# A change to a kernel

A Trainium2 kernel in Tile. Each change is traced through the code before it is run; then its result is given, and at the end why.

## The reference

~~~python
import numpy as np
import jax
import jax.numpy as jnp
def _softmax(x, axis=-1):
    return jax.nn.softmax(x, axis=axis)
def _gelu(x):
    return jax.nn.gelu(x, approximate=True)
def _silu(x):
    return jax.nn.silu(x)
def _sigmoid(x):
    return jax.nn.sigmoid(x)
def _layernorm(x, axis=-1, eps=1e-05):
    m = jnp.mean(x, axis=axis, keepdims=True)
    v = jnp.var(x, axis=axis, keepdims=True)
    return (x - m) / jnp.sqrt(v + eps)
def _scatter_add(tgt, idx, src, axis=0):
    return tgt.at[idx].add(src)
def _segment_sum(src, seg, n):
    return jax.ops.segment_sum(src, seg, n)
kernel_name = 'mk_xattn_seq_d1_seqx_r2_d3dc25'
def setup_inputs(seed: int=0):
    np.random.seed(seed)
    _w = jnp.asarray
    def _rec_inputs():
        import jax
        import jax.numpy as jnp
        _rk = jax.random.key(seed)
        x = -0.0003929 + 0.9999 * jax.random.normal(jax.random.fold_in(_rk, 1), (8, 512, 1024), jnp.float32)
        _lenS = 512 - jax.random.randint(jax.random.fold_in(_rk, 7), (8,), 0, max(1, 512 // 4) + 1, jnp.int32)
        _lenS2 = 512 - jax.random.randint(jax.random.fold_in(_rk, 8), (8,), 0, max(1, 512 // 4) + 1, jnp.int32)
        _ctx_2048P = jax.random.normal(jax.random.fold_in(_rk, 11), (8, 16, 1024), jnp.float32)
        _ctx_2048c = jax.random.dirichlet(jax.random.fold_in(_rk, 511), 0.3 * jnp.ones((16,), jnp.float32), (8, 512))
        _ctx_2048t = jnp.einsum('bsk,bkd->bsd', _ctx_2048c, _ctx_2048P)
        _ctx_2048t = _ctx_2048t * jax.lax.rsqrt(jnp.mean(jnp.square(_ctx_2048t)) + 1e-12) * 0.953939
        ctx_2048 = 2.81802e-05 + 1.00001 * (_ctx_2048t + 0.3 * jax.random.normal(jax.random.fold_in(_rk, 611), (8, 512, 1024), jnp.float32))
        return (x, ctx_2048)
    x, ctx_2048 = _rec_inputs()
    def _L0_xattn_setup():
        import jax, jax.numpy as jnp
        import numpy as np
        B, C1, C2, N = (8, 512, 512, 1024)
        D = C2 // 8
        key = jax.random.key(seed)
        ks = jax.random.split(key, 8)
        s1 = 1.0 / np.sqrt(C1)
        s2 = 1.0 / np.sqrt(C2)
        return {'x1': jax.random.normal(ks[0], (B, C1, N), jnp.float32), 'x2': jax.random.normal(ks[1], (B, C2, N), jnp.float32), 'Wq': jax.random.uniform(ks[2], (D, C1), jnp.float32, -s1, s1), 'bq': jax.random.uniform(ks[3], (D,), jnp.float32, -s1, s1), 'Wk': jax.random.uniform(ks[4], (D, C2), jnp.float32, -s2, s2), 'bk': jax.random.uniform(ks[5], (D,), jnp.float32, -s2, s2), 'Wv': jax.random.uniform(ks[6], (C1, C2), jnp.float32, -s2, s2), 'bv': jax.random.uniform(ks[7], (C1,), jnp.float32, -s2, s2)}
    _L0_xattn_all = _L0_xattn_setup()
    _L0_xattn_in = {k: v for k, v in _L0_xattn_all.items() if k in ('Wq', 'bq', 'Wk', 'bk', 'Wv', 'bv')}
    del _L0_xattn_all
    return {'x': x, 'ctx_2048': ctx_2048, 'L0_xattn_Wq': _L0_xattn_in['Wq'], 'L0_xattn_bq': _L0_xattn_in['bq'], 'L0_xattn_Wk': _L0_xattn_in['Wk'], 'L0_xattn_bk': _L0_xattn_in['bk'], 'L0_xattn_Wv': _L0_xattn_in['Wv'], 'L0_xattn_bv': _L0_xattn_in['bv']}
def reference(x, ctx_2048, L0_xattn_Wq, L0_xattn_bq, L0_xattn_Wk, L0_xattn_bk, L0_xattn_Wv, L0_xattn_bv):
    import jax
    import jax.numpy as jnp
    def _L0_xattn_ref(x1, x2, Wq, bq, Wk, bk, Wv, bv):
        import jax, jax.numpy as jnp
        import numpy as np
        B, C1, C2, N = (8, 512, 512, 1024)
        D = C2 // 8
        q = jnp.einsum('bcn,dc->bnd', x1, Wq) + bq
        k = jnp.einsum('bcn,dc->bdn', x2, Wk) + bk[:, None]
        v = jnp.einsum('bcn,dc->bdn', x2, Wv) + bv[:, None]
        attn = jax.nn.softmax(jnp.einsum('bnd,bdm->bnm', q, k), axis=2)
        attn_out = jnp.einsum('bcm,bnm->bcn', v, attn)
        return attn_out + x1
    x = _L0_xattn_ref(x, ctx_2048, L0_xattn_Wq, L0_xattn_bq, L0_xattn_Wk, L0_xattn_bk, L0_xattn_Wv, L0_xattn_bv)
    return x
_drawn_inputs = setup_inputs
def setup_inputs(seed=0):
    import zlib
    import numpy as np
    out = dict(_drawn_inputs(seed))
    spreads = {}
    factors = {'L0_xattn_bq': 2.746, 'L0_xattn_bk': 8.0}
    for name, (base, spread) in spreads.items():
        noise = np.random.default_rng([zlib.crc32(name.encode()), seed]).standard_normal(out[name].shape)
        drawn = base * np.exp(spread * noise) if base else spread * noise
        out[name] = jnp.asarray(drawn.astype(out[name].dtype))
    for name, factor in factors.items():
        out[name] = (out[name] * factor).astype(out[name].dtype)
    return out
~~~

## The kernel

This version passes the check below. Parts that the changes do not touch are left out, as marked.

~~~python
from contextlib import ExitStack
import concourse.bass as bass
import concourse.tile as tile
from concourse import mybir
from concourse.bass import ts
from concourse.bass_isa import ReduceOp
from concourse._compat import with_exitstack
F32 = mybir.dt.float32
AF = mybir.ActivationFunctionType
ALU = mybir.AluOpType
@with_exitstack
def kernel_body(
# ... lines 13 to 22 left out
):
    nc = tc.nc
    P = 128
    B, C, N = x1.shape
    D = 64
    CT = C // P
    H = 512
    MH = N // P // 2
# ... lines 31 to 33 left out
    sb = ctx.enter_context(tc.tile_pool(name="sb", bufs=1))
# ... lines 35 to 101 left out
    def copied_s4(s):
        s.a["S4"] = sb.tile([P, MH, C // 2], F32, tag="aS4", name=f"aS4_{s.b}")
        nc.scalar.mul(s.a["S4"], s.a["S2"], -1.0)
    def add_s4(s):
        nc.gpsimd.dma_start(s.a["S4"], x2T[s.b, 0, 1], accum_op=ALU.add)
# ... lines 107 to 109 left out
    def end_s1(s):
        nc.gpsimd.dma_start(s.a["S1"], x2T[s.b, 1, 0], accum_op=ALU.add)
# ... lines 112 to 117 left out
    def add_11(s, k):
        nc.gpsimd.dma_start(s.a[k], x2T[s.b, 0, 0], accum_op=ALU.add)
# ... lines 120 to 150 left out
    def scores(s, h, i, bank=None, parts=(slice(0, 512),)):
        if i == 0:
            s.e[h] = sb.tile([P, 2, MH, H], F32, tag=f"e{h}", name=f"e_{s.b}_{h}")
        e = s.e[h]
        name = f"{s.b}_{h}_{i}"
        ps = [
            ps_a.tile([P, H], F32, tag=f"{bank}{g}", name=f"ps_s{bank}{g}_{name}")
            if bank else ps_s.tile([P, H], F32, tag="s", name=f"ps_s{g}_{name}")
            for g in range(2)
        ]
        def score(n):
            for g, r in ((0, lo), (1, hi)):
                nc.tensor.matmul(
                    ps[g][:, n], s.k[r, ts(i, P)], s.q[r, ts(h, H)][:, n], start=True, stop=True
                )
        for n in parts:
            score(n)
        def copy(*halves):
            for g in halves or range(2):
                nc.scalar.copy(e[:, g, i, :], ps[g])
        copy.ps, copy.score = ps, score
        return copy
    def fold(s, h, i, kind, op):
        e = s.e[h]
        if i == 1:
            tag = "r" if (kind, s.b, h) == ("sum", 0, 0) else "fold"
            s.mx[h] = sb.tile([P, 2, H], F32, tag=tag, name=f"{kind}_{s.b}_{h}")
        f = s.mx[h]
        nc.vector.tensor_tensor(f, e[:, :, 0, :] if i == 1 else f, e[:, :, i, :], op)
    def folds(s, h, kind, op, to=MH):
        for i in range(1, to):
            fold(s, h, i, kind, op)
# ... lines 183 to 186 left out
    def highest(s, h, halves=True):
        if halves:
            fold_halves(s, h, ALU.max)
        s.top[h] = sb.tile([P, H], F32, tag="top", name=f"top_{s.b}_{h}", bufs=2)
        nc.gpsimd.partition_all_reduce(s.top[h], s.mx[h][:, 0, :], P, ReduceOp.max)
# ... lines 192 to 194 left out
    def total_0(s):
        s.mx[0] = f = sb.tile([P, 2, H], F32, tag="fold", name=f"sum_{s.b}_0")
        x, y = (s.inner[i, "m"].rearrange("q z k (p f) -> q z k p f", p=D) for i in (1, 2))
# ... lines 198 to 205 left out
    def sum_1(s):
        t = s.t["T3"]
        s.mx[1] = sb.tile([P, 2, H], F32, tag="fold", name=f"sum_{s.b}_1")
        nc.vector.tensor_tensor(s.mx[1], t[:, 0:2, :], t[:, 2:4, :], ALU.add)
        fold_halves(s, 1, ALU.add)
    def total_1(s):
        sum_1(s)
        reduce_total(s, 1)
# ... lines 214 to 225 left out
            nc.vector.tensor_tensor(few[:, 0, :], few[:, 0, :], few[:, 1, :], ALU.add)
            to = row.rearrange("o (z p f) -> (o p) z f", z=2, p=D)
        nc.vector.reciprocal(few, few)
        nc.gpsimd.dma_start(to, few)
    def spread(s, h):
        s.rden[h] = s.den[h]
        queue = nc.sync if s.b >= B - 2 else nc.gpsimd
        queue.dma_start(s.rden[h], s.row[h].broadcast_to([P, H]))
    def shares(s, h):
        invert(s, h)
        spread(s, h)
    def first_exponentials(s, g, i):
        e = s.e[0][:, g, i, :]
        nc.vector.tensor_tensor(e, e, s.top[0], ALU.subtract)
        nc.scalar.activation(e, e, AF.Exp)
    def lower(s, h, i):
        e = s.e[h][:, :, i, :]
        top = s.top[h].unsqueeze(1).to_broadcast([P, 2, H])
        nc.vector.tensor_tensor(e, e, top, ALU.subtract)
    def turn_top(s):
        nc.scalar.mul(s.top[0], s.top[0], -1.0)
    def lower_late(s):
        top = s.top[0].unsqueeze(1).to_broadcast([P, 2, H])
        nc.gpsimd.dma_start(s.e[0][:, :, 3, :], top, accum_op=ALU.add)
    def copy_22(s, j):
        if j == 0:
            s.y["22"] = sb.tile([P, 2, H], F32, tag="y22", name=f"y22_{s.b}")
        nc.scalar.copy(s.y["22"][:, j, :], s.bank["a", j])
    def lowers(s, h, of, to):
        for i in range(of, to):
            lower(s, h, i)
            yield
    def exponential(s, h, i):
        e = s.e[h][:, :, i, :]
        nc.scalar.activation(e, e, AF.Exp)
    def exponentials(s, h, i):
        lower(s, h, i)
        exponential(s, h, i)
    def right_sums(t, k):
        x, y, op = {
            "T1": ("12", "11", ALU.subtract),
            "T2": ("T1", "22", ALU.add),
            "T3": ("22", "12", ALU.add),
            "T2 of T3": ("T3", "11", ALU.subtract),
        }[k]
        nc.vector.tensor_tensor(t[k[:2]], t[x], t[y], op)
    def open_t(s):
# ... lines 273 to 276 left out
        s.t["T3"] = s.t["12"]
# ... lines 278 to 283 left out
    def add_t4(s):
        t4 = s.t["T4"]
        for i in (0, 2):
            nc.gpsimd.dma_start(t4[:, i : i + 2, :], s.t["T2"][:, i : i + 2, :], accum_op=ALU.add)
    def begin_t1(s, i):
        nc.scalar.mul(s.t["T1"][:, i : i + 2, :], s.t["22"][:, i : i + 2, :], -1.0)
    def end_t1(s):
        for i in (0, 2):
            nc.gpsimd.dma_start(
                s.t["T1"][:, i : i + 2, :], s.t["T2"][:, i : i + 2, :], accum_op=ALU.add
            )
    def sum_t3(s, i):
        t3 = s.t["T3"][:, i : i + 2, :]
        nc.gpsimd.dma_start(t3, s.t["22"][:, i : i + 2, :], accum_op=ALU.add)
    def copy_u6(s, j):
        if j == 0:
            s.tmp[6] = sb.tile([P, 2, H], F32, tag="u6", name=f"uy6_{s.b}")
# ... lines 301 to 307 stand in the diff
        for k, i in order if s.b == 0 else sorted(order):
            right_sums({n: v[:, i : i + 2, :] for n, v in s.t.items()}, k)
    def half_sums(s, part, *ks):
        for k in ks:
            right_sums({n: v[:, part, :] for n, v in s.t.items()}, k)
    def parts_6(s, k0):
        def part(j, k):
            nc.tensor.matmul(
                s.bank["a", j], s.a["S2"][:, k, ts(j, P)], s.t["T2"][:, k, :], start=False, stop=False, skip_group_check=True
            )
        if k0 == 0:
# ... lines 319 to 322 left out
        s.tmp[6] = sb.tile([P, 2, H], F32, tag="u6", name=f"uy6_{s.b}")
        for j in range(2):
            for k in (k0, k0 + 1):
                part(j, k)
            nc.scalar.copy(s.tmp[6][:, j, :], s.bank["a", j])
# ... lines 328 to 339 left out
    def sum_y(s, k):
        y = s.y
        if k == "T2":
            for n in ("T1", "T2", "T4"):
                y[n] = sb.tile([P, 2, H], F32, tag=f"y{n}", name=f"y{n}_{s.b}")
            nc.vector.tensor_tensor(y["T2"], y["11"], y["T3"], ALU.add)
        else:
            nc.vector.tensor_tensor(y[k], y["22" if k == "T1" else "21"], y["T2"], ALU.subtract)
# ... lines 348 to 351 left out
    MULT = {
# ... lines 353 to 355 left out
        7: ("S3", "T3", "c", True),
        5: ("S1", "T1", "a", False),
        3: ("S4", "22", "a", False),
        4: ("22", "T4", "c", False),
    }
    def o_bank(s, bank):
        return {"a": "c", "c": "a"}[bank] if s.b == B - 1 else bank
    def multiply(s, stage, i, left, right, n_k, hook=None, rows=range(2)):
# ... lines 364 to 369 left out
        for j in rows:
# ... lines 371 to 384 left out
            if i in (1, 6, 5):
                if j == 0:
                    s.tmp[i] = sb.tile([P, 2, H], F32, tag=f"u{i}", name=f"u{stage}{i}_{s.b}")
                nc.scalar.copy(s.tmp[i][:, j, :], ps)
# ... lines 389 to 399 left out
    LEFT = (
        ("S3", "11", "21", ALU.subtract),
        ("S2", "S3", "22", ALU.subtract),
        ("S1", "21", "22", ALU.add),
        ("S4", "12", "S2", ALU.add),
    )
    def weave(*streams):
        streams = list(streams)
        while streams:
            for stream in list(streams):
                if next(stream, "end") == "end":
                    streams.remove(stream)
# ... lines 412 to 418 left out
    LEFT_SUM = (
        ("S3", "21", "11", ALU.subtract),
        ("S2", "22", "S3", ALU.subtract),
        ("S1", "21", "22", ALU.subtract),
        ("S4", "12", "S2", ALU.subtract),
    )
    def left_stream(s, i, x, tag):
        v = {f"{p + 1}{q + 1}": x[:, ts(q, MH // 2), ts(p, P)] for p in range(2) for q in range(2)}
        sums = sb.tile([P, 4, MH // 2, P], F32, tag=tag, name=f"aI{i}_{s.b}")
        s.inner[i] = v
        for z, (k, x, y, op) in enumerate(LEFT_SUM if i in (1, 2) else LEFT):
            v[k] = sums[:, z]
            nc.vector.tensor_tensor(v[k], v[x], v[y], op)
            yield
    def inner_left(s, i, x, tag):
        weave(left_stream(s, i, x, tag))
    def right_stream(s, i, x, *tags):
        half = x.shape[1] // 2
        v = {f"{q + 1}{r + 1}": x[:, ts(q, half), ts(r, H // 2)] for q in range(2) for r in range(2)}
        last = 4 // len(tags)
        shape = [P, last, half, H // 2]
# ... lines 440 to 442 left out
        if i in (1, 2):
            for z, k in enumerate(("T1", "T2", "T4", "T3")):
                v[k] = sums[z // last][:, z % last]
            s.inner[i, "t"], s.inner[i, "m"] = v, sums[-1][:, last - 2 : last]
            sums_t = (
                ("T1", "12", "11", ALU.subtract),
                ("T3", "22", "12", ALU.add),
# ... lines 450 to 467 left out
    def inner_right(s, i, x, *tags):
        weave(right_stream(s, i, x, *tags))
# ... lines 470 to 499 left out
    def multiply_573(s):
        s.inner["o7"], s.inner["o3"] = inner_w["o7"], inner_w["o3"]
        a = [ps_a.tile([P, H], F32, tag=f"a{j}", name=f"ps_oa{j}_{s.b}_7") for j in range(2)]
        chain, third = inner_parts(s, "o7")
# ... lines 504 to 506 left out
        v = sb.tile([P, H], F32, tag="top", name=f"vo73_{s.b}", bufs=2)
# ... lines 508 to 530 left out
        for x in ORDER573:
# ... lines 532 to 546 left out
            elif x[0] == 4:
                part, k = divmod(x[1], 2)
                if x[1] == 2:
                    s.bank["last"] = last = ps_a.tile([P, H], F32, tag="c0", name="ps_last")
# ... lines 551 to 582 left out
    def copy_o6(s):
        s.tmp[6] = sb.tile([P, 2, H], F32, tag="u6", name=f"uo6_{s.b}")
# ... lines 585 to 590 left out
    def multiply_all_573(s, hook):
# ... lines 592 to 594 left out
        v = sb.tile([P, H], F32, tag="top", name=f"vo73_{s.b}", bufs=2)
# ... lines 596 to 600 left out
        chain, third = inner_parts(s, "o7")
# ... lines 602 to 605 left out
        u5 = s.tmp[5] = sb.tile([P, 2, H], F32, tag="u5", name=f"uo5_{s.b}")
        steps = {
            (7, 1): (chain, True, [c0[:, left]]),
            (7, 7): (third, False, [v7]),
            (7, 6): (chain, False, [c1[:, left]]),
            (7, 2): (c0[:, left], False, []),
            (7, 5): (chain, False, [c0[:, right], c1[:, right]]),
# ... lines 613 to 633 left out
        def complete(b1, v):
            b = b1.rearrange("p (a n) -> p a n", a=2)
            nc.vector.tensor_tensor(b, b, v.unsqueeze(1).to_broadcast([P, 2, H // 2]), ALU.add)
        s.complete = lambda: complete(c1, v7), lambda: complete(u3[:, 1, :], v3)
    def multiply_57(s, hook):
        s.inner["o7"] = inner_w["o7"]
        on, fresh = o_bank(s, "a"), o_bank(s, "c")
        bank = [ps_a.tile([P, H], F32, tag=f"{fresh}{j}", name=f"ps_o{fresh}{j}_{s.b}_7") for j in range(2)]
        s.bank[fresh, 0], s.bank[fresh, 1] = b0, b1 = bank
        chain, third = inner_parts(s, "o7")
        if s.one:
            v = sb.tile([P, H], F32, tag="top", name=f"vo7_{s.b}", bufs=2)[:, left]
        else:
            v = sb.tile([P, 2, H], F32, tag="aI3", name=f"vo7_{s.b}")[:, 0, left]
        s.tmp[5] = sb.tile([P, 2, H], F32, tag="u5", name=f"uo5_{s.b}")
        def plain(i, j, *ks):
            ps, (ka, kb) = s.bank[on, j], (("S1", "T1"), ("S4", "22"))[i == 3]
# ... lines 651 to 659 left out
            if i == 5 and 1 in ks:
                nc.scalar.copy(s.tmp[5][:, j, :], ps)
        plain(5, 0, 0, 1)
        inner_product(s, "o7", 1, chain, True, b0[:, left])
        inner_product(s, "o7", 7, third, True, v)
        hook(0)
        plain(5, 1, 0)
        inner_product(s, "o7", 6, chain, False, b1[:, left])
        hook(1)
        inner_product(s, "o7", 2, b0[:, left], False)
        plain(5, 1, 1)
        inner_product(s, "o7", 5, chain, False, b0[:, right])
        inner_product(s, "o7", 4, b1[:, left], False)
        nc.scalar.copy(b1[:, right], chain)
        plain(3, 0, 0)
        inner_product(s, "o7", 3, b0[:, right], False)
        plain(3, 0, 1)
        plain(3, 1, 0, 1)
        def complete():
            b = b1.rearrange("p (a n) -> p a n", a=2)
            nc.vector.tensor_tensor(b, b, v.unsqueeze(1).to_broadcast([P, 2, H // 2]), ALU.add)
        return complete
    def multiply_seeded(s, i, v_tag, hooks={}, bank=None):
        bank = bank or MULT[i][2]
        def fresh(j):
            s.bank[bank, j] = ps = ps_a.tile(
                [P, H], F32, tag=f"{bank}{j}", name=f"ps_y{bank}{j}_{s.b}_{i}"
            )
            return ps
        b0 = fresh(0)
        if s.six and i == 2:
            chain = ps_s.tile([P, H], F32, tag="s", name=f"ps_i{i}chain_{s.b}")[:, left]
            third = s.third
        else:
            chain, third = s.parts if s.six and i == 6 else inner_parts(s, i)
        if s.six and i == 1:
            s.third = third
            v = s.v1 = sb.tile([P, H // 2], F32, tag="v1", name=f"v1_{s.b}")
        elif v_tag == "top" or s.b == B - 1 and v_tag == "r":
            v = sb.tile([P, H], F32, tag="top", name=f"v{i}_{s.b}", bufs=2)[:, left]
        else:
            v = sb.tile([P, 2, H], F32, tag=v_tag, name=f"v{i}_{s.b}")[:, 0, left]
        seeded = s.six and i in (2, 6, 5)
        if seeded and i == 5:
            nc.scalar.copy(third, s.v6)
        def step(z, ps, opens, out=None, of=None):
            inner_product(s, i, z, ps, opens)
            if out is not None:
                nc.scalar.copy(out, of)
            if z in hooks:
                hooks[z]()
        step(1, chain, True, b0[:, left], chain)
        step(7, third, not seeded, v, third)
        if s.six and i == 6:
            s.v6 = v
        b1 = fresh(1)
        step(6, chain, False, b1[:, left], chain)
        step(2, b0[:, left], False)
        step(5, chain, False, b0[:, right], chain)
        step(4, b1[:, left], False, b1[:, right], chain)
        step(3, b0[:, right], False)
        def complete(b1=b1):
            b = b1.rearrange("p (a n) -> p a n", a=2)
            nc.vector.tensor_tensor(b, b, v.unsqueeze(1).to_broadcast([P, 2, H // 2]), ALU.add)
        return complete
# ... lines 725 to 727 left out
    ORDER41 = (
        (4, 1), ("o1", 7), ("o1", 1), (4, 7), (4, 6), ("o1", 6), (4, 2),
        ("o1", 2), ("o1", 4), ("o1", 5), (4, 5), ("o1", 3), (4, 4), (4, 3),
    )
    ORDER41_6 = (
        (4, 1), (4, 7), (4, 6), (4, 2, 0), ("o1", 7), ("o1", 1), (4, 2, 1), (4, 5, 0),
        ("o1", 6), ("o1", 2), (4, 5, 1), ("o1", 4), ("o1", 5), (4, 4), ("o1", 3), (4, 3),
    )
    ORDER41_7 = (
        (4, 1), (4, 7), ("o1", 7), ("o1", 1), (4, 6), ("o1", 6), ("o1", 2),
        (4, 2), (4, 5), ("o1", 4), ("o1", 5), (4, 4), ("o1", 3), (4, 3),
    )
    ORDER41_3 = (
        *ORDER41[:-2], (4, 4), ("o6", 1), (4, 3), ("o6", 6), ("o6", 7), ("o6", 2), ("o6", 4), ("o6", 5),
    )
    def multiply_41(s, hook=None):
        s.inner["o1"] = inner_w["o1"]
# ... lines 745 to 751 stand in the diff
            s.inner["o6"] = inner_w["o6"]
        to, grow = "ac" if last else "ca"
        c, a = (
            [ps_a.tile([P, H], F32, tag=f"{k}{j}", name=f"ps_o{k}{j}_{s.b}_1") for j in range(2)] for k in (to, grow)
        )
        a0, a1 = ([x[:, left], x[:, right]] for x in a)
        for j in range(2):
            s.bank["four", j], s.bank[to, j], s.bank[grow, j] = (four0, four1)[j], c[j], a[j]
        if last:
            v = sb.tile([P, H], F32, tag="top", name=f"v41_{s.b}", bufs=2)
        else:
            v = sb.tile([P, 2, H], F32, tag="r", name=f"v41_{s.b}")[:, 0]
        v4, v1, copy = v[:, left], v[:, right], nc.scalar.copy
        c0, c1, f0, f1 = ([x[:, left], x[:, right]] for x in (*c, four0, four1))
        if last:
# ... lines 767 to 773 stand in the diff
        else:
            chain, third = inner[0][:, left], inner[1][:, left]
            seeded = s.six and s.b < B - 2
            if seeded:
                nc.scalar.mul(third, s.v6, -1.0)
            steps = {
                (4, 1): (chain, True, [(f0[0], chain)]),
                (4, 7): (third, not seeded, [(v4, third)]),
                (4, 5): (chain, False, [(f0[1], chain)]),
                (4, 4): (f1[0], False, [(f1[1], chain)]),
            }
        steps |= {
            (4, 6): (chain, False, [(f1[0], chain)]),
            (4, 2): (f0[0], False, []),
            (4, 3): (f0[1], False, []),
            ("o1", 7): (c1[1], True, []),
            ("o1", 1): (c1[0], False, [(c0[0], c1[0]), (v1, c1[1])]),
            ("o1", 6): (c1[0], False, [(c1[1], c1[0])]),
            ("o1", 2): (c0[0], False, []),
            ("o1", 4): (c1[0], False, []),
            ("o1", 5): (c1[1], False, [(c0[1], c1[1])]),
            ("o1", 3): (c0[1], False, []),
        }
        def complete(b1, v):
            b = b1.rearrange("p (a n) -> p a n", a=2)
# ... lines 799 to 804 left out
        order = (ORDER41_6, ORDER41_7)[s.b - B + 2] if s.b >= B - 2 else ORDER41_3 if s.three else ORDER41
        for i, z, *ks in order:
# ... lines 807 to 813 left out
            elif (i, z) == ("o6", 7):
                s.third = third_6 = ps_s.tile([P, H], F32, tag="s", name=f"ps_io6third_{s.b}")[:, left]
                s.v6o = sb.tile([P, H // 2], F32, tag="aI3", name=f"vo6_{s.b}")
                steps["o6", 7] = (third_6, True, [(s.v6o, third_6)])
            ps, opens, copies = steps[i, z]
            n_k = s.inner[i]["11"].shape[1]
            ka, kb, _, _ = MULT[z]
            for k in ks or range(n_k):
                nc.tensor.matmul(
                    ps,
                    s.inner[i][ka][:, k, :],
                    s.inner[i, "t"][kb][:, k, :],
# ... lines 826 to 833 left out
            if (i, z) == ("o1", 3):
                complete(c[1], v1)
                if s.three:
# ... lines 837 to 842 left out
            elif (i, z) == ("o6", 1):
                copy(s.m1[:, 1, :], c[1])
        if s.six and not seeded:
            nc.vector.tensor_tensor(v4, v4, s.v6, ALU.subtract)
        complete(four1, v4)
    def join_67(s):
        nc.vector.tensor_tensor(s.tmp[6], s.tmp[6], s.tmp[7], ALU.add)
    def join_61(s):
        s.tmp[6] = sb.tile([P, 2, H], F32, tag="u6", name=f"uy6_{s.b}")
        for j in range(2):
            nc.vector.tensor_tensor(s.tmp[6][:, j, :], s.bank["a", j], s.tmp[1][:, j, :], ALU.add)
    def copy_7(s, j):
        if j == 0:
            s.tmp[7] = sb.tile([P, 2, H], F32, tag="u1", name=f"uy7_{s.b}")
        nc.scalar.mul(s.tmp[7][:, j, :], s.bank["c", j], -1.0)
    def evict_t3(s):
        s.y["T3"] = y = sb.tile([P, 2, H], F32, tag="y12", name=f"yT3_{s.b}")
        for j in range(2):
            nc.vector.tensor_tensor(
                y[:, j, :], s.tmp[7][:, j, :], s.bank["c", j], ALU.subtract
            )
    def scale_y(s, *ks):
        for k in ks:
            rden = s.rden[k in ("T3", "22")].unsqueeze(1).to_broadcast([P, 2, H])
            nc.vector.tensor_tensor(s.y[k], s.y[k], rden, ALU.mult)
    RESULT = {"11": ("c", 1), "22": ("c", 5), "12": ("a", None), "21": ("c", 6)}
    def evict_y(s, k):
        bank, add = RESULT[k]
# ... lines 871 to 875 left out
        for j in (1, 0) if bank == "four" and not s.three else range(2):
            if k == "21":
                nc.vector.tensor_tensor(y[:, j, :], s.tmp[add][:, j, :], s.bank[bank, j], ALU.subtract)
            else:
                nc.vector.tensor_tensor(y[:, j, :], s.bank[bank, j], s.tmp[add][:, j, :], ALU.add)
# ... lines 881 to 883 left out
    def add_x1(s, k):
        nc.gpsimd.dma_start(s.tmp[RESULT[k][1]], block(s, k, x1), accum_op=ALU.add)
    def with_x1(s, k, j):
        r, h = int(k[0]) - 1, int(k[1]) - 1
        x = s.x[:, 2 * r + j, ts(h, H)]
        nc.vector.tensor_tensor(x, x, s.tmp[6 if k == "21" else 5][:, j, :], ALU.add)
    def evict_o(s, k, hook=None, rows=range(2), between=None):
        bank, add = RESULT[k] if k != "11" else ("c" if s.one else "p", None)
        if k == "12" and s.three:
# ... lines 893 to 895 left out
        if s.b == B - 1 and k == "12":
# ... lines 897 to 900 left out
        if s.b == B - 1:
# ... lines 902 to 906 left out
        if add is None:
# ... lines 908 to 912 left out
        else:
            u = s.tmp[add]
            o = sb.tile([P, 2, H], F32, tag="y12", name=f"o{k}_{s.b}") if k == "21" else u
# ... lines 916 to 925 left out
        if hook is None and k in ("12", "22"):
# ... lines 927 to 931 left out
            nc.vector.tensor_tensor(o, o, s.bank["last"][:, left], ALU.add)
# ... lines 933 to 1004 left out
        s.mx[0] = f = sb.tile([P, 2, H], F32, tag="fold", name=f"max_{s.b}_0")
# ... lines 1006 to 1022 left out
        highest(s, 0, halves=False)
# ... lines 1024 to 1062 left out
    def period(s, n, nn, nnn):
        late = s.b >= 1
        five = late and n is not None
# ... lines 1066 to 1072 left out
        def next_queries():
            evict = queries(nn, None if s.six else "c0")
            load_x(nn, x2)
# ... lines 1076 to 1078 left out
        def next_keys():
            keys(nn)
            if nnn:
                load_x(nnn, x1)
        def scores_0(*sums):
            then = scores_and(n, 0, 1 + s.six, "c", next_queries if nn else nothing)
            if s.six:
                add_t4(s)
                if nn:
                    copy_u6(s, 0)
                    copy_u6(s, 1)
                    nc.gpsimd.dma_start(s.tmp[6], s.tmp[1], accum_op=ALU.add)
# ... lines 1091 to 1093 left out
                weave(folds(n, 0, "max", ALU.max), *sums, singly(*early))
                highest(n, 0)
            elif s.b:
                sums_7, = sums
                if s.b == 1:
                    weave(left_values("o3", "S4"), left_values("o6", "S2"))
                if nn is None:
                    next(sums_7)
                weave(sums_7, folds(n, 0, "max", ALU.max))
                highest(n, 0)
            return then
        def while_11(j):
            if five and j == 0 and nn:
                exponential(n, 0, 3)
        def while_57(j):
            if nn:
                exponential(n, 1, j)
            elif j == 0:
# ... lines 1112 to 1114 left out
        def while_41(x):
            if x == ("o1", 6):
                exponential(n, 0, 2)
                copy_yt4(s, 0)
            elif x == ("o1", 5):
                copy_yt4(s, 1)
        def while_573(x):
            i = {(7, 1): 0, (3, 6): 1, (3, 5): 2}.get(x)
            if i is not None:
# ... lines 1124 to 1126 left out
                elif i == 1:
                    sum_t3(n, 0)
# ... lines 1129 to 1136 left out
        if s.b == 0:
# ... lines 1138 to 1147 left out
            fold(s, 0, 3, "sum", ALU.add)
            weave(left_stream(s, 5, s.a["S1"], "i2"))
# ... lines 1150 to 1154 left out
            load_x(nn, x1)
# ... lines 1156 to 1158 left out
            sum_e(s, "T3")
            weave(right_stream(s, 5, s.t["T1"], "y21", "u5"))
            total_1(s)
# ... lines 1162 to 1164 left out
            shares(s, 0)
            weave(left_stream(s, 7, s.a["S3"], "yT4"), right_stream(s, 7, s.t["T3"], "yT1", "yT2"))
            complete_5 = multiply_seeded(s, 5, "r")
            value_sums("S4")
            weave(left_stream(s, 3, s.a["S4"], "aI3"), right_stream(s, 3, s.t["22"], "eT1"))
            complete_5()
            complete_7 = multiply_seeded(s, 7, "y12")
            fold(n, 0, 1, "max", ALU.max)
            complete_7()
            copy_7(s, 0)
            fold(n, 0, 2, "max", ALU.max)
            fold(n, 0, 3, "max", ALU.max)
            highest(n, 0)
            shares(s, 1)
            complete_3 = multiply_seeded(s, 3, "r", {7: lambda: copy_7(s, 1)}, "c")
            join_67(s)
            evict_y(s, "22")
            weave(left_values("o7", "21"))
            lower(n, 0, 0)
            lower(n, 0, 1)
            complete_3()
            evict_t3(s)
            weave(left_stream(s, 4, s.a["22"], "a12"), right_stream(s, 4, s.t["T4"], "eT2"))
            scale_y(s, "11", "T3", "22")
        else:
            complete_1 = multiply_seeded(s, 1, "y11", {
                4: lambda: copied_s4(s), 6: lambda: begin_t1(s, 2) if (s.six or s.lent) and s.b > 2 else None
            } if s.b > 1 else {2: lambda: exponential(s, 1, 3)})
            early = s.b > 1 and n is not None
            if not s.six:
                complete_1()
            sum_e(s, *(("T2 of T3",) if s.six or s.lent else ("T2",) if early else ("T1", "T2")))
            if s.six or s.lent:
                end_t1(s)
            sums_5 = (
                left_stream(s, 5, s.a["S1"], "i2"),
                right_stream(s, 5, s.t["T1"], *(("aI3", "y21") if s.six else ("yT1", "yT2") if s.lent else ("y21", "u1"))),
            )
            sums_7 = right_stream(s, 7, s.t["T3"], *(("y21", "u1") if s.lent else ("yT1", "yT2")))
            if s.lent:
# ... lines 1205 to 1215 stand in the diff
                for leave in s.leave:
                    leave()
            if n and not early:
                invert(s, 0)
            if s.b > 1 and not s.six:
                add_s4(s)
            if s.six:
                weave(left_stream(s, 6, s.a["S2"], "i2"), right_stream(s, 6, s.t["T2"], "yT2", "y21"))
            else:
                if s.b == 1:
                    weave(sums_5[0], left_values("o1", "11"))
                if n and nn is None:
                    next(sums_5[1])
                    weave(sums_5[0])
                weave(*sums_5)
            if n is None:
                invert(s, 0)
# ... lines 1233 to 1239 stand in the diff
            if n is None:
# ... lines 1241 to 1250 stand in the diff
                copy_t4(s, (0,))
                multiply_seeded(s, 6, "top", {6: lambda: copy_t4(s, (2,))})
            else:
                if n:
                    copy_t4(s)
                    add_t4(s)
                first(6)
            if s.six:
                weave(left_stream(s, 7, s.a["S3"], "yT4"), sums_7)
            else:
                if n:
                    weave(left_stream(s, 7, s.a["S3"], "yT4"))
                if s.b == 1:
                    sum_a(s, "S4")
                    total_1(s)
            if n:
                if nn is None:
                    spread(s, 0)
                evict_q = scores_0(*(sums_5 if s.six else (sums_7,)))
# ... lines 1270 to 1276 stand in the diff
                )
            else:
# ... lines 1279 to 1285 stand in the diff
                    leave()
            if n:
                sums_3 = right_stream(s, 3, s.t["22"], "eT2" if s.six else "eT1")
                if s.six:
                    if nn is None:
                        complete_7()
                    weave(left_stream(s, 3, s.a["S4"], "a12"))
                    if s.b > 1:
                        spread(s, 1)
                    else:
                        shares(s, 1)
                    if nn:
                        complete_7()
                    weave(sums_3)
                else:
                    next(sums_3)
                    if s.b == 1:
                        shares(s, 1)
                    weave(*([left_stream(s, 3, s.a["S4"], "aI3")] if nn else []), sums_3)
                if nn or not s.six:
# ... lines 1306 to 1311 stand in the diff
                    lower(n, 0, 1)
                complete_5 = multiply_seeded(s, 5, "yT4", {7: lambda: copy_7(s, 0), 6: lambda: copy_7(s, 1)}, "a")
                nc.gpsimd.dma_start(s.tmp[6], s.tmp[7], accum_op=ALU.add)
                complete_5()
                if nn is None:
                    lower(n, 0, 0)
# ... lines 1318 to 1327 stand in the diff
                lower(n, 0, 1)
            complete_3 = multiply_seeded(s, 3, "r", hooks, "c")
            if s.six:
                lower(n, 0, 2)
                turn_top(n)
# ... lines 1333 to 1344 stand in the diff
                weave(right_4)
            if n:
                weave(left_stream(s, 4, s.a["22"], "aI3" if s.six else "a12"), right_stream(s, 4, s.t["T4"], "eT1" if s.six else "eT2"))
            if s.six and s.b > 1:
                scale_y(s, "11")
                inner_right(s, "o1", s.y["11"], "i2")
            complete_3()
            evict_t3(s)
        if n:
            if s.b:
                load_a(n, "11")
            if nn is None:
                load_x(n, x1)
            if nn:
                scores_and(n, 1, 2, "a", nothing)
# ... lines 1360 to 1369 stand in the diff
                if s.b:
                    begin_s1(n)
                    end_s1(n)
                next_keys()
        if five and nn is None:
            scale_y(s, "T3")
            fold(n, 1, 1, "max", ALU.max)
            sum_y(s, "T2")
            fold(n, 1, 2, "max", ALU.max)
        elif s.three:
            scale_y(s, "T3")
            fold(n, 1, 1, "max", ALU.max)
            sum_y(s, "T2")
            fold(n, 1, 2, "max", ALU.max)
            fold(n, 1, 3, "max", ALU.max)
            inner_right(s, "o6", s.y["T2"], sb.tile([P, 4, 1, H // 2], F32, tag="u5", name=f"eIo6_{s.b}"))
            both = sb.tile([P, 2, 4, 1, H // 2], F32, tag="eT2", name=f"eIo37_{s.b}")
            inner_right(s, "o7", s.y["T3"], both[:, 1])
            scale_y(s, "22")
        elif five:
            scale_y(s, "11")
            weave(
                right_stream(s, "o1", s.y["11"], "i2"),
                in_turn(singly(lambda: scale_y(s, "T3")), folds(n, 1, "max", ALU.max, 2)),
            )
            sum_y(s, "T2")
            fold(n, 1, 2, "max", ALU.max)
            scale_y(s, "22")
        else:
            if late:
                scale_y(s, "T3", "22")
            sum_y(s, "T2")
            if s.b == 0:
                sum_y(s, "T1")
        hooks = {}
        if s.b == 0:
            hooks = {6: lambda: exponential(n, 0, 1)}
        if five:
            if s.three:
                products = multiply_41(s, while_41)
                next(products)
                inner_right(s, "o3", s.y["22"], both[:, 0])
# ... lines 1412 to 1420 stand in the diff
                if nn:
                    copy_yt4(s)
                if s.six:
                    exponential(n, 0, 2)
            if nn is None:
                begin_s1(n)
                end_s1(n)
        elif late:
            weave(multiply_41(s))
        else:
            complete_4 = multiply_seeded(s, 4, "r", hooks)
            copy_first(n, 0)
            complete_4()
            begin_s1(n)
            end_s1(n)
        if n:
            load_a(n, "12")
        if nn:
            load_a(nn, "21", "22")
        evict_y(s, "21")
        scale_y(s, "21")
        if five and nn:
            nc.gpsimd.dma_start(s.y["T4"], s.y["21"], accum_op=ALU.add)
        if n is None:
            sum_y(s, "T1")
        if five:
            if not s.three:
                next(sums_o7)
            if nn is None:
                scale_y(s, "22")
            if s.three:
                products = multiply_all_573(s, while_573)
                next(products)
                join_o6(s)
                copy_o6(s)
            sum_y(s, "T1")
            weave(
                in_turn(lowers(n, 0, MH if s.six else 2, MH), lowers(n, 1, 0, 2)),
                iter(()) if s.three else sums_o7,
# ... lines 1460 to 1463 left out
        if n is None:
            sum_y(s, "T4")
            inner_right(s, "o7", s.y["T3"], "eT1")
        if s.b == 0:
            second(1)
        if s.b == 0:
            exponentials(n, 0, 2)
            lower(n, 0, 3)
            add_tile(n, 0, 2)
            inner_right(s, "o7", s.y["T3"], "eT1")
            weave(folds(n, 1, "max", ALU.max))
            highest(n, 1)
            inner_left(n, 1, n.a["11"], "i2")
        if not s.three:
# ... lines 1478 to 1480 left out
        if five and not s.six:
# ... lines 1482 to 1484 left out
        elif n:
            add_x1(s, "21")
        else:
            nc.gpsimd.dma_start(s.x[:, 2:4, 0:H], s.tmp[6], accum_op=ALU.add)
# ... lines 1489 to 1493 left out
        if n:
            if five:
                sums_1 = left_stream(n, 1, n.a["11"], "i2")
                next(sums_1)
                weave(
                    sums_1,
                    singly(lambda: lower(n, 1, 2), lambda: lower(n, 1, 3) if nn else sum_y(s, "T4")),
                )
        if n is None:
            inner_right(s, "o3", s.y["22"], "eT2")
            multiply_573(s)
        elif s.three:
            weave(products)
            complete_7, complete_3 = s.complete
        elif late:
            complete_7 = multiply_57(s, while_57)
            if five:
                if nn is None:
                    exponential(n, 1, 1)
                exponential(n, 1, 2)
                if nn:
                    exponential(n, 1, 3)
                early_s2()
        else:
            complete_7 = multiply_57(s, lambda j: early_s2() if j else None)
            add_11(n, "S3")
            exponentials(n, 1, 0)
        if n is None:
            pass
        elif s.three:
            sums_2 = left_stream(n, 2, n.a["12"], "aI3")
            sums_n1 = right_stream(n, 1, n.e[0][:, 0], "yT2", "yT1")
            for stream in (sums_2, sums_n1, sums_2, sums_n1):
                next(stream)
        elif late:
            if s.six:
                sums_n1 = right_stream(n, 1, n.e[0][:, 0], "yT2", "yT1")
                next(sums_n1)
            complete_7()
        else:
            complete_7()
        if n:
            leave = evict_o(s, "22", between=complete_7 if s.three else None)
            if nn is None:
                lower(n, 1, 3)
        if five:
            if not s.three:
                open_t(n)
            if nn:
                if not n.six and not n.lent:
                    sum_e(n, "T1")
                if not s.three:
                    sum_t3(n, 0)
                sum_t3(n, 2)
                if n.six or n.lent:
                    begin_t1(n, 0)
                    if not s.three:
                        begin_t1(n, 2)
        if five and not n.six:
# ... lines 1553 to 1556 left out
        if n:
            if s.three:
                weave(sums_2)
                complete_3()
                weave(sums_n1)
                last = evict_o(s, "12")
                weave(right_stream(n, 2, n.e[0][:, 1], "eT4"))
            else:
                weave(
                    in_turn(
                        sums_n1 if s.six else right_stream(n, 1, n.e[0][:, 0], "yT1", "yT2"),
                        singly(*([lambda: lower(n, 1, 3)] if s.b == 0 else [])),
                        right_stream(n, 2, n.e[0][:, 1], "eT4"),
                    ),
                    left_stream(n, 2, n.a["12"], "aI3" if n.b > 1 else "aS4"),
                )
                last = evict_o(s, "12")
                if nn is None:
                    exponential(n, 1, 3)
            if five:
                negate(n, "S3")
                add_11(n, "S3")
            n.leave = [last, leave] if n.six else [last] if five else [leave, last]
            second(4)
            if five:
# ... lines 1582 to 1624 left out
~~~

## The check

Each version is built for the chip and then run in the instruction-level simulator with its race detector on. The run must end, and the outputs must be finite and agree with the reference within bounds. A version can fail by a data race, a semaphore race, a deadlock, NaN or inf, wrong values, a read of memory that it has not written, or a refusal by the build. The simulator fills memory that was never written with NaN and refuses most reads of bytes that still belong to an earlier tile. Tile gives a tile its slot at its first write; tiles of one tag take their slots in the order in which the code first writes them, while other ready work may be reordered; a deadlock over slots is found when the kernel is built. The race detector takes semaphore waits and drains, with what follows from them, as order. Queue order serves between TensorE's matmuls and transposes, except in the row-tile case below; on another engine it does not order a compute instruction's write after an earlier compute instruction's read, whatever the distance. It also counts as data races, when nothing orders them, two engines on one PSUM bank and 32-partition quadrant, reads included; two matmuls from different row tiles of one tiling mode into one bank and quadrant; and two Pool instructions in which different Q7 cores both read or both write the same 16 partitions, the cores being counted from each operand's start partition. A wait on an engine's compute instruction covers its earlier compute instructions. Most reads of SBUF or PSUM bytes last written under another tensor's name are refused, padding included.

## Change 1, to the kernel above

~~~diff
--- before.py
+++ after.py
@@ -301,7 +301,7 @@
         nc.scalar.copy(s.tmp[6][:, j, :], s.bank["a", j])
     def copy_u1(s, j):
         if j == 0:
-            s.tmp[1] = sb.tile([P, 2, H], F32, tag="y22" if s.six else "yT1", name=f"uy1_{s.b}")
+            s.tmp[1] = sb.tile([P, 2, H], F32, tag="y22" if s.six or s.b == B - 1 else "yT1", name=f"uy1_{s.b}")
         nc.scalar.copy(s.tmp[1][:, j, :], s.bank["a", j])
     def sum_e(s, *ks):
         order = [(k, i) for i in (0, 2) for k in ks]
@@ -745,7 +745,7 @@
         last = s.b == B - 1
         *inner, four0, four1 = (
             ps_s.tile([P, H], F32, tag="s", name=f"ps_i4{k}_{s.b}")
-            for k in (() if last else ("third", "chain") if s.three else ("chain", "third")) + ("b0", "b1")
+            for k in (("third",) if last else ("third", "chain") if s.three else ("chain", "third")) + ("b0", "b1")
         )
         if s.three:
             inner.reverse()
@@ -767,7 +767,7 @@
             chain = f0[1]
             steps = {
                 (4, 1): (chain, True, []),
-                (4, 7): (f0[0], False, [(v4, f0[0]), (f0[0], chain)]),
+                (4, 7): (inner[0][:, left], True, [(f0[0], chain), (v4, inner[0][:, left])]),
                 (4, 5): (chain, False, [(f1[1], chain)]),
                 (4, 4): (f1[0], False, []),
             }
@@ -1205,11 +1205,7 @@
                 sums_5, sums_7 = (sums_5[0], sums_7), sums_5[1]
             if not early:
                 sum_t3(s, 0)
-                if n:
-                    sum_t3(s, 2)
-                else:
-                    t3 = s.t["T3"][:, 2:4, :]
-                    nc.vector.tensor_tensor(t3, t3, s.t["22"][:, 2:4, :], ALU.add)
+                sum_t3(s, 2)
             if s.six:
                 add_s4(s)
             if n:
@@ -1233,7 +1229,7 @@
                 spread(s, 0)
                 weave(left_stream(s, 7, s.a["S3"], "yT4"))
             complete_2 = multiply_seeded(
-                s, 2, "yT1" if s.six else "y22", {
+                s, 2, "yT1" if s.six else "y22" if n else "top", {
                     7: lambda: begin_6(s) if s.six else None, 5: lambda: copy_u1(s, 0), 4: lambda: copy_u1(s, 1)
                 }
             )
@@ -1241,10 +1237,14 @@
                 copy_t4(s)
                 add_t4(s)
                 inner_left(s, 4, s.a["22"], "a12")
-            if s.b > 1:
+            if n is None:
+                weave(sums_7)
+            elif s.b > 1:
                 total_1(s)
             complete_2()
             evict_y(s, "11")
+            if n is None:
+                total_1(s)
             if early:
                 invert(s, 0)
             if s.six:
@@ -1270,7 +1270,7 @@
                 if nn:
                     spread(s, 0)
             if n is None:
-                weave(sums_7, left_stream(s, 3, s.a["S4"], "aI3"))
+                weave(left_stream(s, 3, s.a["S4"], "aI3"))
             if s.six:
                 complete_7 = multiply_seeded(
                     s, 7, "y12", {6: evict_q} if nn else {}
@@ -1279,7 +1279,7 @@
                 complete_5 = multiply_seeded(s, 5, "top", {6: evict_q} if five and nn else {}, "a")
             if not s.six:
                 complete_5()
-            if s.b > 1 and not s.six:
+            if n and s.b > 1 and not s.six:
                 shares(s, 1)
             if n is None:
                 for leave in s.leave:
@@ -1306,6 +1306,7 @@
                     lower(n, 0, 0)
             else:
                 inner_right(s, 3, s.t["22"], "eT1")
+                scale_y(s, "11")
             hooks = {}
             if s.six:
                 if nn:
@@ -1318,10 +1319,20 @@
                     lower(n, 0, 1)
                 hooks |= {1: lambda: copy_22(s, 0), 7: lambda: copy_22(s, 1)}
             else:
-                complete_7 = multiply_seeded(s, 7, "y12")
+                complete_7 = multiply_seeded(
+                    s, 7, "y12", {} if n else {6: lambda: copy_22(s, 0), 4: lambda: copy_22(s, 1)}
+                )
                 complete_7()
-                hooks[7] = lambda: copy_7(s, 1)
+                if n is None:
+                    shares(s, 1)
+                    inner_right(s, "o1", s.y["11"], "i2")
                 copy_7(s, 0)
+                if n:
+                    hooks[7] = lambda: copy_7(s, 1)
+                else:
+                    copy_7(s, 1)
+                    nc.gpsimd.dma_start(s.tmp[6], s.tmp[7], accum_op=ALU.add)
+                    nc.gpsimd.dma_start(s.y["22"], s.tmp[6], accum_op=ALU.add)
             if n:
                 hooks |= {6: lambda: exponential(n, 0, 0), 4: lambda: exponential(n, 0, 1)}
             if n and not s.six:
@@ -1333,12 +1344,9 @@
                 nc.gpsimd.dma_start(s.y["22"], s.tmp[6], accum_op=ALU.add)
                 lower_late(n)
             if n is None:
-                scale_y(s, "11")
-                inner_right(s, "o1", s.y["11"], "i2")
-            if n is None:
                 right_4 = right_stream(s, 4, s.t["T4"], "eT2")
                 next(right_4)
-            if not s.six:
+            if n and not s.six:
                 join_67(s)
                 evict_y(s, "22")
             if n is None:
@@ -1360,10 +1368,11 @@
             else:
                 scores(n, 1, 0)()
                 scores(n, 1, 1)()
-                third = scores(n, 1, 2, "a")
+                third = scores(n, 1, 3 if five else 2, "a")
                 third(0)
-                scores(n, 1, 3)()
-                third(1)
+                scores(n, 1, 2 if five else 3)()
+                if not five:
+                    third(1)
             if s.b == 0:
                 exponential(n, 0, 0)
             if nn:
@@ -1412,9 +1421,9 @@
                 highest(n, 1)
                 next(products, None)
             else:
+                products = multiply_41(s, None if nn else lambda x: third(1) if x == (4, 1) else None)
+                next(products)
                 fold(n, 1, 3, "max", ALU.max)
-                products = multiply_41(s)
-                next(products)
                 highest(n, 1)
                 sums_o7 = right_stream(s, "o7", s.y["T3"], "eT2" if s.six else "eT1")
                 next(products, None)
~~~

### Trace

1. The hunks, in order.
- H1: `s.tmp[1]` of batch B-1 moves from tag "yT1" to "y22".
- H2, H3: the last `multiply_41` gains a PSUM tile "third" of tag "s". Step (4,7) opens it with `True`, then copies `f0[0]` from `chain` and `v4` from it.
- H4: `sum_t3(s, 2)` (Pool DMA accumulate) replaces the VectorE add for `n is None`.
- H5: `v` of product 2 moves from "y22" to "top" for `n is None`.
- H6: for `n is None`, `weave(sums_7)` moves ahead of `complete_2()` and `total_1` moves behind `evict_y(s, "11")`.
- H7: `sums_7` leaves the later weave.
- H8: `shares(s, 1)` is skipped there for `n is None`.
- H9: `scale_y(s, "11")` follows `inner_right(s, 3, ...)`.
- H10: for `n is None`, `copy_22` hooks in product 7, then `shares`, `inner_right("o1")`, both `copy_7`, and two DMA accumulates.
- H11: the old `scale_y`/`inner_right` go; `join_67` and `evict_y(s, "22")` need `n`.
- H12: with `nn is None`, score tiles 2 and 3 swap banks, and `third(1)` is held back if `five`.
- H13: `multiply_41` is created before `fold(n, 1, 3)`, with a hook calling `third(1)` at (4,1).

2. H2, H3. B = 8, so `last` is batch 7, order `ORDER41_7`: (4,1), (4,7), ..., (4,6), (4,2), (4,5), (4,4), (4,3). Live "s" tiles: third, b0, b1, three against four on the non-last path, so the slot count suffices.
 (4,1) opens `f0[1]` with start, clearing the bits of bank b0 and setting them on the right columns. The Trainium skill, "PSUM — Partial Sum Buffer", states that a matmul without the first flag overwrites where the bit is clear and that ScalarE writes leave bits alone.
 Before the change, (4,7) wrote `f0[0]` by matmul, setting its bits. ScalarE then seeded it from `chain`, and (4,2) `(f0[0], False, [])` accumulated on the seed.
 After the change no matmul writes `f0[0]` before (4,2), so its bits are clear. Does (4,2) drop the seed?
 The non-last path also seeds `f0[0]` by a copy alone, but there `chain` lies in another bank and b0 receives no start. The same holds for `b0[:, left]` in `multiply_seeded`. Those seeds rely on bits left set by earlier full-width matmuls into the bank, such as `scores`.
 In the last path the start of (4,1) hits b0 itself. `f0[0]` and `f0[1]` are the left and right slices of `four0`, one [P, 512] fp32 bank.

3. The sibling steps confirm the idiom. `("o1", 7): (c1[1], True, [])` is followed by `("o1", 1): (c1[0], False, ...)`, which overwrites on clear bits and so sets them. In `steps` of `multiply_all_573`, `(7, 7): (third, False, ...)` follows `(7, 1): (chain, True, ...)`. The old (4,7) was likewise the first matmul on cleared columns, with `False`, giving a clean product 7 for `v4`. That passing behaviour shows that the start of (4,1) clears the left half.
 New sequence on `f0[0]`: bits cleared by (4,1); ScalarE copy of product 1; first matmul of (4,2), k = 0, without start, overwrites; later k accumulate. The result is P2 in place of P1 + P2.
 The `start=` argument (lines 826 to 833) is left out; the `opens` flag of the table is the printed evidence. No hook is passed in `weave(multiply_41(s))`, and no other step names `f0[0]`. Bank "four" 0 feeds `evict_y(s, "21")`. One quarter of y21 of batch 7 lacks an inner product of the size of the result. The values are finite, since the copy and the matmul both write those bytes.

4. H1, H5 and slots of "y22". Batch 7 order: `s.tmp[1]` ("y22", written at hook z=5 of product 2), read by `evict_y(s, "11")`, then `s.y["22"]` written in product 7. All readers that the printed lines show precede that write. `v` of product 2 on "top" (2 slots) is read by `complete_2`; the previous "top" tiles are consumed by `lower` calls and `complete_7` of the earlier period. The next "top" tile is `v` of product 5. No cycle shows.

5. H6. `sums_7` takes "yT1", "yT2" (or the swapped pair if `s.lent`). It now runs while `s.tmp[1]` is live, and H1 has taken `s.tmp[1]` off "yT1", which closes that wait. It reads `s.t["T3"]` after both `sum_t3` DMAs; Tile orders the read after the DMA completion. `total_1` reads only T3 and writes "fold"; `invert(s, 0)` for `n is None` stands earlier.

6. H4. Both halves add `s.t["22"]` into T3 by fp32 DMA accumulate from the Pool queue, which the Trainium skill, "DMA: Bandwidth & Descriptors", names as the queue for accumulation. The sum equals the removed add.

7. H8, H9, H10. `scale_y(s, "11")` reads `s.rden[0]`, set by `spread(s, 0)` earlier; it runs once, as H11 removes the old call. `shares(s, 1)` still precedes `scale_y(s, "T3", "22")`.
 `copy_22` reads `s.bank["a", j]` after product 5 was completed into bank "a" and before product 3, which goes to "c". Old y22: `RESULT["22"]` = ("c", 5) with lines 871 to 875 left out. The new form is bank a plus (u6 + u7), the same form as the `s.six` branch: `copy_22`, `s.tmp[6] += s.tmp[7]`, `s.y["22"] += s.tmp[6]`. Both copies precede the DMA, and `copy_7(s, 1)` precedes the seeding of product 3 into "c". `s.tmp[7]` on "u1" is still read by `evict_t3` unchanged.

8. H12, H13, batch 6 (`n` = 7, `nn` None, `five`). Tile 3 lies in a0, a1; `third(0)` copies half 0; tile 2 goes through "s" and is copied before `fold(n, 1, 2)`. Half 1 of tile 3 is copied at hook (4,1), and `fold(n, 1, 3)` follows `next(products)`. Whether the hook fires before the first yield lies in left-out lines 826 to 833 and 837 to 842. (4,1) is the first entry of `ORDER41_6`, and it uses "s" tiles only, so a1 is released before any later write of tag a1. If the fold were traced first, it would read unwritten bytes of `e`; the printed lines do not show that. With `nn` set the hook is `None` and the fold merely moves.

9. Weighing. Steps 4 to 8 show no slot cycle and no unordered access. The hook timing of step 8 is undecided and only possible. The fault of steps 2 and 3 holds on every schedule: the simulator follows the written-bits, (4,1) clears bank b0, and (4,2) overwrites the seeded `f0[0]`. The forecast is finite but wrong values in batch 7.

Verdict before the run: it gives wrong values (chance of passing: 12 in 100).

### Result

The version gave wrong values.

~~~text
output 0 (8, 512, 1024): relative error 2.744e-02 (under 2e-2 is asked for); farthest at (7, 501, 185): 4.661428451538086 for 2.0903472900390625
~~~

## Trying a fix

Steps 2 and 3 found it: index 7 of (7, 501, 185) is the last batch, where (4, 2) overwrites the product-1 seed in `f0[0]`. A lost partial product gives the finite relative error of 2.744e-02. Opening the chain outside `four0` spares its written-bits.

~~~diff
--- before.py
+++ after.py
@@ -765,8 +765,8 @@
         c0, c1, f0, f1 = ([x[:, left], x[:, right]] for x in (*c, four0, four1))
         if last:
-            chain = f0[1]
+            chain, third = inner[0][:, left], inner[0][:, right]
             steps = {
                 (4, 1): (chain, True, []),
-                (4, 7): (inner[0][:, left], True, [(f0[0], chain), (v4, inner[0][:, left])]),
+                (4, 7): (third, False, [(f0[0], chain), (v4, third)]),
                 (4, 5): (chain, False, [(f1[1], chain)]),
                 (4, 4): (f1[0], False, []),
@@ -786,5 +786,5 @@
             (4, 6): (chain, False, [(f1[0], chain)]),
             (4, 2): (f0[0], False, []),
-            (4, 3): (f0[1], False, []),
+            (4, 3): (chain, False, [(f0[1], chain)]) if last else (f0[1], False, []),
             ("o1", 7): (c1[1], True, []),
             ("o1", 1): (c1[0], False, [(c0[0], c1[0]), (v1, c1[1])]),
~~~

The start of (4, 1) now clears only the extra bank; (4, 7) overwrites its cleared right half, and (4, 3) finishes the chain before `f0[1]` is copied. Three "s" tiles remain. `f0[0]` now relies on left-half bits from earlier matmuls, as `f1[0]` already does. Left-out copy handling and a second fault in the other hunks are the remaining risks; a pass is likely. Chance of passing: 83 in 100.

The patched version gave wrong values.

~~~text
output 0 (8, 512, 1024): relative error 5.893e-02 (under 2e-2 is asked for); farthest at (7, 123, 916): -5.712467193603516 for -0.8567115664482117
~~~

### A second try, on top of the first

The first cause stands, but its patch fell short: row 123 and column 916 name output block "12" of batch 7, while y21 enters `T4`, hence block "21". Block "12" was not the farthest before, so the patch likely broke it. Moving the chain out of `four0` took away the start that opened `f0[1]` and left its right-half bit set. A later product of that batch seeds an "s" bank by copy and likely needs that bit; its lines are left out, so this is an inference. A repair can set the bits of `f0[0]` after (4, 1) and leave both halves of `four0` set. Product 7 written there without a start does both. The extra tile and the changed (4, 7) are thus the faulty lines; undoing them also restores the slot rotation of "s". All other hunks stay.

~~~diff
--- before.py
+++ after.py
@@ -746,5 +746,5 @@
         *inner, four0, four1 = (
             ps_s.tile([P, H], F32, tag="s", name=f"ps_i4{k}_{s.b}")
-            for k in (("third",) if last else ("third", "chain") if s.three else ("chain", "third")) + ("b0", "b1")
+            for k in (() if last else ("third", "chain") if s.three else ("chain", "third")) + ("b0", "b1")
         )
         if s.three:
@@ -765,8 +765,8 @@
         c0, c1, f0, f1 = ([x[:, left], x[:, right]] for x in (*c, four0, four1))
         if last:
-            chain, third = inner[0][:, left], inner[0][:, right]
+            chain = f0[1]
             steps = {
                 (4, 1): (chain, True, []),
-                (4, 7): (third, False, [(f0[0], chain), (v4, third)]),
+                (4, 7): (f0[0], False, [(v4, f0[0]), (f0[0], chain)]),
                 (4, 5): (chain, False, [(f1[1], chain)]),
                 (4, 4): (f1[0], False, []),
@@ -786,5 +786,5 @@
             (4, 6): (chain, False, [(f1[0], chain)]),
             (4, 2): (f0[0], False, []),
-            (4, 3): (chain, False, [(f0[1], chain)]) if last else (f0[1], False, []),
+            (4, 3): (f0[1], False, []),
             ("o1", 7): (c1[1], True, []),
             ("o1", 1): (c1[0], False, [(c0[0], c1[0]), (v1, c1[1])]),
~~~

Product 7 sets the bits of `f0[0]` before the seed is copied, so (4, 2) adds to it, and `four0` ends with both halves set. The two "s" tiles per last call match the passing kernel, so its bank history returns. The remaining risk is a fault in the other hunks, such as the reordered evictions of batch 7, which wrong values could have hidden; a pass is likelier than not. Chance of passing: 83 in 100.

The patched version passed the check.

The pass confirms that restoring the two places in `multiply_41` cures the fault, with the other hunks kept; no run tested those hunks singly, and the patched version was not run on a chip. It gives up the separate "third" tile, so product 7 again uses `f0[0]` before the seed. The second try's right-half bit in an "s" bank is a guess at left-out lines, which the pass does not prove.

## Why change 1 failed

The Trainium skill, "PSUM — Partial Sum Buffer", gives the deciding rule: the opening matmul clears the written-bits of the whole bank on the 32-partition quadrants that it writes, ScalarE writes leave them alone, and a later matmul without the flag overwrites where the bit is clear.

The passing kernel also seeds `f0[0]` from `chain` by a copy. What protected that seed was `(4, 7): (f0[0], False, ...)`, which first wrote those columns by matmul and set their bits. By the same page, a trn2 chip would give the wrong sums with no error.

The trace in hindsight. Steps 2 and 3 decided it by the real cause. One piece of step 3 does not hold: its example from `multiply_all_573` does not confirm the idiom. The verdict does not rest on it.

Several steps rested on left-out lines. Step 3 read `opens` as the `start=` argument and assumed that `chain` and `third` from `inner_parts` share a bank. The printed `multiply_57` speaks against that assumption: it opens both with `True` and then continues `chain` with `False`, which would lose the partial sum in a shared bank. Step 5's "`total_1` reads only T3" did not see `reduce_total`. Step 7 matched the new y22 to the `s.six` form without the body of `evict_y`.

The first run ended with finite values and no refused read, which settles step 8's doubt: `fold(n, 1, 3, ...)` read no unwritten bytes. The completed build confirms that steps 4 and 5 missed no slot deadlock. The patched version passed with the hunks of steps 4 to 8 in place, so the check found no second fault in them together.

To carry over. When a matmul is moved off a PSUM region that a ScalarE copy seeds for later accumulation, check whether an opening matmul elsewhere in the same bank has cleared that region's written-bits. If so, find the matmul that sets them again before the accumulating one.
